# A change to a kernel

A Trainium2 kernel in Tile for eight cores. Each change is traced through the code before it is run; then its result is given, and at the end why.

## The inputs

From the reference program:

~~~python
kernel_name = 'mk_metaformer_d1_conv_nchw768_r4_2f63f2'
_drawn_inputs = setup_float32
def setup_float32(seed: int=0):
    np.random.seed(seed)
    _w = jnp.asarray
    def _rec_inputs():
        import jax
        import jax.numpy as jnp
        _gk = jax.random.key(0)
        x = -0.0002221 + 1 * jax.random.normal(jax.random.fold_in(_gk, 1), (8, 192, 16, 16), jnp.float32)
        return x
    x = _rec_inputs()
    def _L0_conv_setup():
        import jax, jax.numpy as jnp
        import numpy as np
        K = 7
        PAD = K // 2
        EPS = 1e-12
        def _offsets():
            offs = []
            offs += [(i, i) for i in range(K)]
            offs += [(i, K // 2) for i in range(K)]
            offs += [(i, K - 1 - i) for i in range(K)]
            offs += [(K // 2, i) for i in range(K)]
            return offs
        key = jax.random.key(0)
        k1, k2, k3 = jax.random.split(key, 3)
        B, C, H, W = (8, 192, 16, 16)
        OUT_C = 192
        feature = jax.random.normal(k1, (B, C, H, W), dtype=jnp.float32)
        conv_w = jax.random.normal(k2, (OUT_C, C + 4 * K), dtype=jnp.float32) * 0.02
        conv_b = jax.random.normal(k3, (OUT_C,), dtype=jnp.float32) * 0.02
        return {'feature': feature, 'conv_w': conv_w, 'conv_b': conv_b}
    _L0_conv_all = _L0_conv_setup()
    _L0_conv_in = {k: v for k, v in _L0_conv_all.items() if k in ('conv_w', 'conv_b')}
    del _L0_conv_all
    def _L0_ffn_setup():
        import jax, jax.numpy as jnp
        import numpy as np
        E = 8
        TOP_K = 2
        CAP_RATIO = 1.2
        key = jax.random.key(0)
        k1, k2, k3, k4 = jax.random.split(key, 4)
        B, L, D, H = (2, 512, 192, 512)
        x = jax.random.normal(k1, (B, L, D), dtype=jnp.float32)
        Wg = jax.random.normal(k2, (D, E), dtype=jnp.float32) * 0.02
        W1 = jax.random.normal(k3, (E, D, 2 * H), dtype=jnp.float32) * 0.02
        W2 = jax.random.normal(k4, (E, H, D), dtype=jnp.float32) * 0.02
        return {'x': x, 'Wg': Wg, 'W1': W1, 'W2': W2}
    _L0_ffn_all = _L0_ffn_setup()
    _L0_ffn_in = {k: v for k, v in _L0_ffn_all.items() if k in ('Wg', 'W1', 'W2')}
    del _L0_ffn_all
    return {'x': x, 'L0_conv_conv_w': _L0_conv_in['conv_w'], 'L0_conv_conv_b': _L0_conv_in['conv_b'], 'L0_ffn_Wg': _L0_ffn_in['Wg'], 'L0_ffn_W1': _L0_ffn_in['W1'], 'L0_ffn_W2': _L0_ffn_in['W2']}
def setup_float32(seed=0):
    import zlib
    import numpy as np
    out = dict(_drawn_inputs(seed))
    spreads = {}
    factors = {'L0_conv_conv_b': 2.894, 'L0_ffn_Wg': 5.361, 'L0_ffn_W1': 4.639, 'L0_ffn_W2': 4.642}
    for name, (base, spread) in spreads.items():
        noise = np.random.default_rng([zlib.crc32(name.encode()), seed]).standard_normal(out[name].shape)
        drawn = base * np.exp(spread * noise) if base else spread * noise
        out[name] = jnp.asarray(drawn.astype(out[name].dtype))
    for name, factor in factors.items():
        out[name] = (out[name] * factor).astype(out[name].dtype)
    return out
def setup_inputs():
    return {k: jnp.asarray(v).astype(jnp.bfloat16) for k, v in setup_float32(0).items()}
~~~

## The kernel

This version passes the check below.

~~~python
import numpy as np
import concourse.bass as bass
from concourse import mybir
from concourse.libnrt import PhysicalAddress, get_dma_mask_from_physical, logical_to_physical_core_id
F32 = mybir.dt.float32
BF16 = mybir.dt.bfloat16
U32 = mybir.dt.uint32
ALU = mybir.AluOpType
ACTF = mybir.ActivationFunctionType
POOL = mybir.EngineType.Pool
SP = mybir.EngineType.SP
ORDERED = {mybir.EngineType.PE, mybir.EngineType.DVE, mybir.EngineType.Activation, POOL}
B, C, HW = 8, 192, 256
E, H = 8, 512
CAP = 307
PAD = 52
S = 96
ND = 2
GROUPS = [list(range(8))]
def input_shard_spec():
    return {"x": (("core_a", "core_b", "hbm"), None, None, None)}
def offsets():
    K = 7
    o = [(i, i) for i in range(K)] + [(i, 3) for i in range(K)]
    o += [(i, K - 1 - i) for i in range(K)] + [(3, i) for i in range(K)]
    return [(r - 3, c - 3) for r, c in o]
def valid_table():
    t = np.zeros((128, 2, 28), np.float32)
    for blk in range(2):
        for p in range(128):
            h, w = divmod(blk * 128 + p, 16)
            for k, (dr, dc) in enumerate(offsets()):
                t[p, blk, k] = 0 <= h + dr < 16 and 0 <= w + dc < 16
    return t.reshape(128, 56)
def kernel(tc, ins, outs):
    nc = tc.nc
    x, out = ins["x"], outs[0]
    cw_d, cb_d = ins["L0_conv_conv_w"], ins["L0_conv_conv_b"]
    wg_d, w1_d, w2_d = ins["L0_ffn_Wg"], ins["L0_ffn_W1"], ins["L0_ffn_W2"]
    vt_d = nc.inline_tensor(valid_table(), name="valid_tab")
    with (
        tc.sbuf_pool(name="c", bufs=1) as cp,
        tc.sbuf_pool(name="wk", bufs=3) as wk,
        tc.psum_pool(name="ps", bufs=1) as ps,
        tc.manual_schedule(engines=ORDERED),
    ):
        def bank(i, shape, dtype, name):
            return ps.tile(shape, dtype, name=name, tag=f"b{i}")
        xc = cp.tile([96, 2, 256], BF16, name="xc")
        nc.sync.dma_start(xc[:], x[0].rearrange("(j p) h w -> p j (h w)", p=96))
        cw = cp.tile([96, 2, 220], BF16, name="cw")
        nc.scalar.dma_start(cw[:], cw_d.rearrange("(j p) c -> p j c", p=96))
        wcT = cp.tile([29, 192], BF16, name="wcT")
        nc.sync.dma_start(wcT[28:29, :], cb_d.rearrange("(a c) -> a c", a=1))
        vt = cp.tile([128, 2, 28], F32, name="vt")
        nc.sync.dma_start(vt[:], vt_d[:, :].rearrange("p (b k) -> p b k", b=2))
        w1, w2 = [], []
        def load_expert(e):
            a = cp.tile([128, 3, 512], BF16, name=f"w1_{e}")
            for hlf in range(2):
                nc.sync.dma_start(a[64 * hlf:64 * hlf + 64],
                                  w1_d[e, :, 512 * hlf:512 * hlf + 512].rearrange("(j p) f -> p j f", p=64))
            b = cp.tile([128, 4, 192], BF16, name=f"w2_{e}")
            nc.sync.dma_start(b[:], w2_d[e].rearrange("(p b) d -> p b d", b=4))
            w1.append(a)
            w2.append(b)
        wg = cp.tile([128, 2, 8], BF16, name="wg")
        load_expert(0)
        for e in range(1, E):
            load_expert(e)
            if e == 1:
                nc.sync.dma_start(wg[:, 0, :], wg_d[0:128, :])
                nc.sync.dma_start(wg[0:64, 1, :], wg_d[128:192, :])
        spin = cp.tile([1, 1], F32, name="spin")
        nc.vector.memset(spin[:], 0.0)
        nc.scalar.activation(spin[:], spin[:], ACTF.Silu)
        shift = cp.tile([128, 384], BF16, name="shift")
        nc.vector.memset(shift[:], 1.0)
        nc.gpsimd.affine_select(shift[:], shift[:], [[-1, 384]], ALU.is_equal, 0.0, base=128, channel_multiplier=1)
        ident = shift[:, 128:256]
        prods = cp.tile([96, 13, 2, PAD + 256], BF16, name="prods")
        nc.vector.memset(prods[:, :, :, 0:PAD], 0.0)
        neg1 = cp.tile([96, 96], BF16, name="neg1")
        nc.vector.memset(neg1[:], -1.0)
        cen = cp.tile([96, 96], BF16, name="cen")
        nc.vector.tensor_scalar(cen[:], ident[:96, :96], 192.0, -1.0, op0=ALU.mult, op1=ALU.add)
        ones = cp.tile([128, 256], BF16, name="ones")
        nc.vector.memset(ones[:], 1.0)
        mh = cp.tile([128, 4], F32, name="mh")
        nc.vector.memset(mh[:], -0.5)
        corrT = [cp.tile([29, 128], BF16, name=f"corrT{b}") for b in range(2)]
        for b in range(2):
            nc.vector.memset(corrT[b][:], 1.0)
        nc.gpsimd.memset(prods[:, :, :, PAD + 204:PAD + 256], 0.0)
        lo = cp.tile([128, 2, 256], BF16, name="lo")
        nc.gpsimd.memset(lo[:, :, 192:256], 0.0)
        iota8 = cp.tile([128, 8], F32, name="iota8")
        nc.gpsimd.iota(iota8[:], [[1, 8]], base=0, channel_multiplier=0, allow_small_or_imprecise_dtypes=True)
        def spin_pe(n, i):
            idle = bank(i, [128, 256], F32, "idle")
            for _ in range(n):
                nc.tensor.matmul(idle[:], ones[:, 0:128], ones[:], start=True, stop=True)
        cps = [bank(i, [96, 256], F32, f"cps{i}") for i in range(2)]
        for j in range(2):
            for i in range(2):
                nc.tensor.matmul(cps[j][:], (cen if i == j else neg1)[:], xc[:, i, :], start=(i == 0), stop=(i == 1))
        cc_ = cp.tile([96, 2, 256], BF16, name="cc_")
        nc.scalar.mul(cc_[:, 0, :], cps[0][:], 1.0 / 192)
        nc.vector.tensor_scalar(cc_[:, 1, :], cps[1][:], 1.0 / 192, None, op0=ALU.mult)
        for j in range(2):
            nc.scalar.activation(prods[:, 12, j, PAD:PAD + 256], cps[j][:], ACTF.Square, scale=1.0 / 192)
        WT = cp.tile([96, 2, 192], BF16, name="WT")
        wps = bank(3, [96, 2, 192], BF16, "wps")
        for oj in range(2):
            for j in range(2):
                nc.tensor.transpose(wps[:, j, 96 * oj:96 * oj + 96], cw[:, oj, 96 * j:96 * j + 96], ident[:96, :96])
        nc.scalar.copy(WT[:], wps[:])
        wcps = bank(4, [28, 192], BF16, "wcps")
        for oj in range(2):
            nc.tensor.transpose(wcps[:, 96 * oj:96 * oj + 96], cw[:, oj, 192:220], ident[:96, :96])
        X = [bank(i, [128, 192], F32, f"X{i}") for i in (2, 6)]
        for blk in range(2):
            for j in range(2):
                nc.tensor.matmul(X[blk][:, 96 * j:96 * j + 96], xc[:, j, 128 * blk:128 * blk + 128], ident[:96, :96],
                                 start=(j == 0), stop=True, skip_group_check=True)
        R0 = bank(5, [128, 4], F32, "R0")
        def window(k, n0, j):
            return prods[:, k, j, PAD + n0:PAD + n0 + 128]
        for blk in range(2):
            for j in range(2):
                nc.tensor.matmul(R0[:, 2 + blk:3 + blk], xc[:, j, 128 * blk:128 * blk + 128], ones[:96, 0:1],
                                 start=(j == 0), stop=(j == 1))
        for blk in range(2):
            for j in range(2):
                nc.tensor.matmul(R0[:, blk:blk + 1], window(12, 128 * blk, j), ones[:96, 0:1],
                                 start=(j == 0), stop=(j == 1))
        offs = offsets()
        flat = [dr * 16 + dc for dr, dc in offs]
        half = [(o, s) for o, s in enumerate(flat) if s > 0]
        index = {dd: o for o, dd in enumerate(offs)}
        pooled = [2, 5]
        def product(k):
            o, s = half[k]
            eng = nc.gpsimd if k in pooled else nc.vector
            eng.tensor_tensor(prods[:, k, :, PAD:PAD + 256 - s], cc_[:, :, 0:256 - s], cc_[:, :, s:256], ALU.mult)
        corr = [bank(1, [128, 28], F32, "corr0"), bank(5, [128, 28], F32, "corr1")]
        def product_sums(k, blk):
            o, s = half[k]
            neg = index[(-offs[o][0], -offs[o][1])]
            for col, n0 in ((o, 128 * blk), (neg, 128 * blk - s)):
                for j in range(2):
                    nc.tensor.matmul(corr[blk][:, col:col + 1], window(k, n0, j), ones[:96, 0:1],
                                     start=(j == 0), stop=(j == 1))
        def centre_sums(blk):
            for j in range(2):
                nc.tensor.matmul(corr[blk][:, 3:28:7], window(12, 128 * blk, j), ones[:96, 0:4],
                                 start=(j == 0), stop=(j == 1))
        order = [k for k in range(12) if k not in pooled]
        product(pooled[0])
        for k in order[:4]:
            product(k)
        pw = cp.tile([128, 2, 2], F32, name="pw")
        rq = cp.tile([128, 2, 2], F32, name="rq")
        nc.vector.tensor_scalar(pw[:, 0, :], R0[:, 0:2], 1.0 / 192, 1e-6, op0=ALU.mult, op1=ALU.add)
        nc.vector.tensor_copy(pw[:, 1, :], R0[:, 0:2])
        nc.gpsimd.tensor_tensor(rq[:].rearrange("p a b -> p (a b)"), pw[:].rearrange("p a b -> p (a b)"), mh[:],
                                ALU.pow)
        nm = cp.tile([128, 2], F32, name="nm")
        nc.vector.tensor_scalar(nm[:], R0[:, 2:4], -1.0 / 192, None, op0=ALU.mult)
        product(pooled[1])
        for k in order[4:8]:
            product(k)
        r = rq[:, 0, :]
        q = cp.tile([128, 2, 1], F32, name="q")
        qb = cp.tile([128, 2], BF16, name="qb")
        nrm = cp.tile([128, 2], F32, name="nrm")
        qv = cp.tile([128, 2, 28], F32, name="qv")
        nc.vector.scalar_tensor_tensor(q[:, :, 0], r, 1e12, rq[:, 1, :], ALU.mult, ALU.min)
        nc.vector.tensor_tensor(nrm[:], r, nm[:], ALU.mult)
        nc.vector.tensor_copy(qb[:], q[:, :, 0])
        product(order[8])
        nc.vector.tensor_tensor(qv[:], vt[:], q[:].to_broadcast([128, 2, 28]), ALU.mult)
        product(order[9])
        wsp = bank(3, [128, 192], F32, "wsp")
        for j in range(2):
            nc.tensor.matmul(wsp[:], ones[:96, 0:128], WT[:, j, :], start=(j == 0), stop=(j == 1))
        WX = bank(0, [128, 2, 192], F32, "WX")
        for blk in range(2):
            for j in range(2):
                nc.tensor.matmul(WX[:, blk, :], xc[:, j, 128 * blk:128 * blk + 128], WT[:, j, :],
                                 start=(j == 0), stop=(j == 1))
        centre_sums(0)
        for k in order[:5] + pooled[:1]:
            product_sums(k, 0)
        centre_sums(1)
        for k in order[:3]:
            product_sums(k, 1)
        ws = cp.tile([128, 192], F32, name="ws")
        nc.scalar.copy(ws[:], wsp[:])
        nc.scalar.copy(wcT[0:28, :], wcps[:])
        rwx = [cp.tile([128, 192], F32, name=f"rwx{b}") for b in range(2)]
        rws = [cp.tile([128, 192], F32, name=f"rws{b}") for b in range(2)]
        for blk in range(2):
            nc.scalar.mul(rwx[blk][:], WX[:, blk, :], rq[:, 0, blk:blk + 1])
            nc.scalar.mul(rws[blk][:], ws[:], nrm[:, blk:blk + 1])
            nc.gpsimd.tensor_tensor(rwx[blk][:], rwx[blk][:], rws[blk][:], ALU.add)
        for k in order[5:8]:
            product_sums(k, 0)
        qh = cp.tile([128, 2, 28], F32, name="qh")
        def shifted_q(blk, i):
            qs = bank(i, [128, 28], F32, "qs")
            for o, s in enumerate(flat):
                cross = s > 0 if blk == 0 else s < 0
                near = 128 + s
                far = s if blk == 0 else 256 + s
                nc.tensor.matmul(qs[:, o:o + 1], shift[:, near:near + 128], qb[:, blk:blk + 1], start=True,
                                 stop=not cross, skip_group_check=True)
                if cross:
                    nc.tensor.matmul(qs[:, o:o + 1], shift[:, far:far + 128], qb[:, 1 - blk:2 - blk], start=False,
                                     stop=True, skip_group_check=True)
            nc.vector.tensor_tensor(qh[:, blk, :], qs[:], qv[:, blk, :], ALU.mult)
        shifted_q(0, 7)
        for k in order[8:] + pooled[1:]:
            product_sums(k, 0)
        acc = cp.tile([128, 2, 192], F32, name="acc")
        st = cp.tile([128, 2, 6], F32, name="st")
        mv = cp.tile([128, 2, 2], F32, name="mv")
        r2 = [cp.tile([128, 1], F32, name=f"r2{b}") for b in range(2)]
        nmr = cp.tile([128, 2, 1], F32, name="nmr")
        xln = cp.tile([128, 2, 192], F32, name="xln")
        hh = [cp.tile([128, 256], BF16, name=f"hh{b}") for b in range(2)]
        xT = cp.tile([128, 3, 256], BF16, name="xT")
        lT = cp.tile([128, 2, 256], BF16, name="lT")
        corrm = [cp.tile([128, 28], BF16, name=f"corrm{b}") for b in range(2)]
        def corr_scale(blk):
            nc.vector.tensor_tensor(corrm[blk][:], corr[blk][:], qh[:, blk, :], ALU.mult)
        def corr_turn(blk):
            cT = bank(4 - blk, [28, 128], BF16, "cT")
            nc.tensor.transpose(cT[:], corrm[blk][:], ident)
            nc.scalar.copy(corrT[blk][0:28, :], cT[:])
        def corr_conv(blk):
            nc.tensor.matmul(X[blk][:], corrT[blk][:], wcT[:], start=False, stop=True, skip_group_check=True)
        def y_sum(blk):
            nc.vector.tensor_tensor(acc[:, blk, :], X[blk][:], rwx[blk][:], ALU.add)
        def y_stats(blk):
            nc.vector.bn_stats(st[:, blk, :], acc[:, blk, :])
            y_var(blk)
        def y_var(blk):
            nc.vector.bn_aggr(mv[:, blk, :], st[:, blk, :])
            nc.vector.tensor_scalar(r2[blk][:], mv[:, blk, 1:2], 1e-5, None, op0=ALU.add)
            nc.gpsimd.tensor_tensor(r2[blk][:], r2[blk][:], mh[:, 0:1], ALU.pow)
        def normalize(blk):
            for cols, src in ((slice(0, 192), slice(0, 192)), (slice(192, 256), slice(0, 64))):
                nc.vector.tensor_scalar(hh[blk][:, cols], acc[:, blk, src], mv[:, blk, 0:1], r2[blk][:],
                                        op0=ALU.subtract, op1=ALU.mult)
        def to_channels(blk, i):
            xTp = bank(i, [128, 3, 128], BF16, "xTp")
            for j in range(3):
                nc.tensor.transpose(xTp[:, j, :], hh[blk][:, 64 * j:64 * j + 128], ident)
            nc.vector.tensor_copy(xT[:, :, 128 * blk:128 * blk + 128], xTp[:])
        def low_parts(blk):
            nc.vector.scalar_tensor_tensor(nmr[:, blk, :], mv[:, blk, 0:1], -1.0, r2[blk][:], ALU.mult, ALU.mult)
            nc.scalar.activation(xln[:, blk, :], acc[:, blk, :], ACTF.Identity, bias=nmr[:, blk, :],
                                 scale=r2[blk][:])
            nc.gpsimd.tensor_tensor(lo[:, blk, 0:192], xln[:, blk, :], hh[blk][:, 0:192], ALU.subtract)
        def low_to_channels(blk):
            lTp = bank(5 + blk, [128, 2, 128], BF16, "lTp")
            for j in range(2):
                nc.tensor.transpose(lTp[:, j, :], lo[:, blk, 128 * j:128 * j + 128], ident)
            nc.scalar.copy(lT[:, :, 128 * blk:128 * blk + 128], lTp[:])
        nc.gpsimd.memset(wg[64:128, 1, :], 0.0)
        below = cp.tile([8, 8], BF16, name="below")
        nc.gpsimd.memset(below[:], 2.0)
        nc.gpsimd.affine_select(below[:], below[:], [[1, 8]], ALU.is_gt, 0.0, base=0, channel_multiplier=-1)
        tri = cp.tile([128, 128], BF16, name="tri")
        nc.gpsimd.memset(tri[:], 2.0)
        nc.gpsimd.affine_select(tri[:], tri[:], [[1, 128]], ALU.is_ge, 0.0, base=0, channel_multiplier=-1)
        nc.gpsimd.affine_select(tri[:], tri[:], [[1, 128]], ALU.not_equal, 1.0, base=0, channel_multiplier=-1)
        twos = cp.tile([128, 128], BF16, name="twos")
        nc.gpsimd.memset(twos[:], 2.0)
        slots = cp.tile([128, S], BF16, name="slots")
        nc.gpsimd.iota(slots[:], [[2, S]], base=1, channel_multiplier=0, allow_small_or_imprecise_dtypes=True)
        pid = nc.gpsimd.partition_id()
        lower = cp.tile([8, 1, 128], BF16, name="lower")
        nc.gpsimd.tensor_copy(lower[:], below[:, bass.ds(pid, 1)].unsqueeze(2).to_broadcast([8, 1, 128]))
        lgs = cp.tile([128, 2, 8], F32, name="lgs")
        mx = cp.tile([128, 2, 8], F32, name="mx")
        mi = cp.tile([128, 2, 8], U32, name="mi")
        mif = cp.tile([128, 2, 2, 1], F32, name="mif")
        oh = cp.tile([128, 4, 8], BF16, name="oh")
        ohv = oh[:].rearrange("p (b k) e -> p b (k e)", b=2)
        mine = cp.tile([1, 16], BF16, name="mine")
        every = cp.tile([8, 16], BF16, name="every")
        ohw = cp.tile([128, 4, 8], F32, name="ohw")
        wt = cp.tile([128, 2, 8], F32, name="wt")
        def logits():
            lg = bank(7, [128, 2, 8], F32, "lg")
            for blk in range(2):
                cols = slice(128 * blk, 128 * blk + 128)
                for j in range(2):
                    nc.tensor.matmul(lg[:, blk, :], xT[:, 2 * j, cols], wg[:, j, :], start=(j == 0), stop=False)
                for j in range(2):
                    nc.tensor.matmul(lg[:, blk, :], lT[:, j, cols], wg[:, j, :], start=False, stop=(j == 1))
            return lg
        def route(lg):
            nc.vector.tensor_copy(lgs[:], lg[:])
            for blk in range(2):
                nc.vector.max(mx[:, blk, :], lgs[:, blk, :])
            for blk in range(2):
                nc.vector.max_index(mi[:, blk, :], mx[:, blk, :], lgs[:, blk, :])
            nc.vector.tensor_copy(mif[:].rearrange("p b k o -> p b (k o)"), mi[:, :, 0:2])
            nc.vector.tensor_tensor(oh[:], iota8[:].unsqueeze(1).to_broadcast([128, 4, 8]),
                                    mif[:].rearrange("p b k o -> p (b k) o").to_broadcast([128, 4, 8]), ALU.is_equal)
        def counts():
            cntp = bank(7, [1, 16], F32, "cntp")
            for blk in range(2):
                nc.tensor.matmul(cntp[:], ones[:, 0:1], ohv[:, blk, :], start=(blk == 0), stop=(blk == 1))
            nc.scalar.copy(mine[:], cntp[:])
            with tc.collective(replica_groups=GROUPS, shared_outs=[every[:]], sems=1, stream="cnt") as cc:
                (recv,) = cc.sems
                inc = cc.remote_dma_broadcast_einops(every[:], mine[:], remote_sem=recv, repeat="R p f -> S (R p) f")
                cc.wait_inc(recv, inc, acquire=[every[:]])
        def route_weights():
            dd = cp.tile([128, 2, 1], F32, name="dd")
            nc.gpsimd.tensor_tensor(dd[:], mx[:, :, 0:1], mx[:, :, 1:2], ALU.subtract)
            th = cp.tile([128, 2, 1], F32, name="th")
            nc.scalar.activation(th[:], dd[:], ACTF.Tanh, scale=0.5)
            w12 = cp.tile([128, 2, 2, 1], F32, name="w12")
            nc.gpsimd.tensor_scalar(w12[:, :, 0, :], th[:], 0.5, 0.5, op0=ALU.mult, op1=ALU.add)
            nc.gpsimd.tensor_scalar(w12[:, :, 1, :], th[:], -0.5, 0.5, op0=ALU.mult, op1=ALU.add)
            nc.gpsimd.tensor_tensor(ohw[:], oh[:], w12[:].rearrange("p b k o -> p (b k) o").to_broadcast([128, 4, 8]),
                                    ALU.mult)
        rank = cp.tile([128, 2, 16], F32, name="rank")
        ranks = cp.tile([128, 2, 8], F32, name="ranks")
        wtb = cp.tile([128, 2, 8], BF16, name="wtb")
        flag = cp.tile([1, 1], U32, name="flag")
        def rank_tokens():
            rk = bank(7, [128, 2, 16], F32, "rk")
            for blk in range(2):
                nc.tensor.matmul(rk[:, blk, :], tri[:], ohv[:, blk, :], start=True, stop=(blk == 0))
                if blk:
                    nc.tensor.matmul(rk[:, blk, :], twos[:], ohv[:, 0, :], start=False, stop=True)
            nc.vector.tensor_copy(rank[:], rk[:])
            nc.vector.tensor_tensor(ranks[:], rank[:, :, 0:8], rank[:, :, 8:16], ALU.add)
        def overflow_flag():
            n8 = cp.tile([1, 8], F32, name="n8")
            top = cp.tile([1, 8], F32, name="top")
            nc.vector.tensor_tensor(n8[:], mine[:, 0:8], mine[:, 8:16], ALU.add)
            nc.vector.max(top[:], n8[:])
            nc.vector.tensor_copy(flag[:], top[:, 0:1])
        def capacity():
            low = bank(7, [128, 16], F32, "low")
            nc.tensor.matmul(low[:], lower[:, 0, :], every[:], start=True, stop=True)
            pos = cp.tile([128, 2, 16], F32, name="pos")
            nc.vector.tensor_tensor(pos[:], rank[:], low[:].unsqueeze(1).to_broadcast([128, 2, 16]), ALU.add)
            kw = cp.tile([128, 2, 16], F32, name="kw")
            nc.vector.scalar_tensor_tensor(kw[:], pos[:], float(2 * CAP - 1),
                                           ohw[:].rearrange("p (b k) e -> p b (k e)", b=2), ALU.is_le, ALU.mult)
            nc.vector.tensor_tensor(wt[:], kw[:, :, 0:8], kw[:, :, 8:16], ALU.add)
            nc.vector.tensor_copy(wtb[:], wt[:])
        fin = cp.tile([128, 2, 192], BF16, name="fin")
        oT = cp.tile([96, 2, 256], BF16, name="oT")
        land = cp.tile([96, 8, 2, 256], BF16, name="land")
        acts, ups = {}, {}
        def up_mm(e, parts, rhs, n, banks):
            ups[e] = []
            for (h0, h1), (gi, ui) in zip(parts, banks):
                g = bank(gi, [128, h1 - h0, n], F32, "g")
                u = bank(ui, [128, h1 - h0, n], F32, "u")
                ups[e].append((h0, h1, g, u))
                for hb in range(h0, h1):
                    for j in range(3):
                        for hlf, dst in ((1, u), (0, g)):
                            pp = slice(64 * hlf, 64 * hlf + 64)
                            nc.tensor.matmul(dst[:, hb - h0, :], w1[e % E][pp, (j + hlf) % 3, hb:512:4], rhs(pp, j),
                                             start=(j == 0), stop=(j == 2), tile_position=(64 * hlf, 0))
            acts[e] = wk.tile([128, 4, n], BF16, name="act", tag=f"act{n}", bufs=4)
        def silu(e):
            for i, (h0, h1, g, u) in enumerate(ups[e]):
                n = u.shape[2]
                sg = wk.tile([128, h1 - h0, n], BF16, name="sg", tag=f"sg{n}", bufs=4)
                nc.scalar.activation(sg[:], u[:], ACTF.Silu)
                ups[e][i] = (h0, h1, g, sg)
        def mult(e):
            for h0, h1, g, sg in ups.pop(e):
                nc.vector.tensor_tensor(acts[e][:, h0:h1, :], g[:], sg[:], ALU.mult)
        def up_all(d, gi, ui):
            cols = slice(128 * (d // E), 128 * (d // E) + 128)
            up_mm(d, [(0, 4)], lambda pp, j: xT[pp, j, cols], 128, [(gi, ui)])
        def down_all(d, y):
            for hb in range(4):
                nc.tensor.matmul(y, acts[d][:, hb, :], w2[d % E][:, hb, :], start=(hb == 0), stop=(hb == 3))
        pick = [cp.tile([128, 2, S], BF16, name=f"pick{e}") for e in range(E)]
        xg, put, outp = {}, {}, []
        def pick_slots(e):
            for blk in range(2):
                nc.vector.tensor_scalar(pick[e][:, blk, :], slots[:], ranks[:, blk, e:e + 1], None, op0=ALU.is_equal)
        def gather(e):
            xp = bank(2, [128, 3, S], F32, "xp")
            for j in range(3):
                for blk in range(2):
                    nc.tensor.matmul(xp[:, j, :], hh[blk][:, 64 * j:64 * j + 128], pick[e][:, blk, :],
                                     start=(blk == 0), stop=(blk == 1))
            pp = bank(7, [S, 2, 128], BF16, "pp")
            for blk in range(2):
                nc.tensor.transpose(pp[:, blk, :], pick[e][:, blk, :], ident)
            xg[e] = wk.tile([128, 3, S], BF16, name="xg", tag="xg", bufs=3)
            nc.vector.tensor_copy(xg[e][:], xp[:])
            put[e] = wk.tile([S, 2, 128], BF16, name="put", tag="put", bufs=4)
            nc.scalar.copy(put[e][:], pp[:])
        def up(e, parts=1):
            i = e % 2
            if parts == 1:
                up_mm(e, [(0, 4)], lambda pp, j: xg[e][pp, j, :], S, [(i, 3 + i)])
            else:
                up_mm(e, [(0, 2), (2, 4)], lambda pp, j: xg[e][pp, j, :], S, [(i, 3 + i), (1 - i, 4 - i)])
        yps, yss = {}, {}
        def down(e, half=None):
            d0, d1 = (0, 192) if half is None else (96 * half, 96 * half + 96)
            if not half:
                yss[e] = wk.tile([S, 192], BF16, name="ys", tag="ys", bufs=3)
                ws = wk.tile([S, 1], F32, name="ws", tag="ws", bufs=3)
                yps[e] = ws
            y = bank(5, [S, 256], F32, "y")
            if not half:
                for blk in range(2):
                    nc.tensor.matmul(y[:, 200:201], pick[e][:, blk, :], wtb[:, blk, e:e + 1],
                                     start=(blk == 0), stop=(blk == 1))
            for hb in range(4):
                nc.tensor.matmul(y[:, 0:d1 - d0], acts[e][:, hb, :], w2[e][:, hb, d0:d1],
                                 start=(hb == 0), stop=(hb == 3))
            if not half:
                nc.scalar.copy(yps[e][:], y[:, 200:201])
            nc.scalar.mul(yss[e][:, d0:d1], y[:, 0:d1 - d0], yps[e][:])
        def scatter(e, half=None):
            d = slice(0, 192) if half is None else slice(96 * half, 96 * half + 96)
            if not outp:
                outp.append(bank(6, [128, 2, 192], F32, "outp"))
            for blk in range(2):
                nc.tensor.matmul(outp[0][:, blk, d], put[e][:, blk, :], yss[e][:, d],
                                 start=(e == ND and blk == 0), stop=(e == E - 1), skip_group_check=True)
        ov = out.rearrange("b (j p) h w -> p b j (h w)", p=96)
        def finish(j, i):
            d = slice(96 * j, 96 * j + 96)
            nc.vector.tensor_tensor(fin[:, :, d], outp[0][:, :, d], acc[:, :, d], ALU.add)
            oTp = bank(i, [96, 2, 128], BF16, "oTp")
            for blk in range(2):
                nc.tensor.transpose(oTp[:, blk, :], fin[:, blk, d], ident)
            nc.scalar.copy(oT[:, j, :], oTp[:].rearrange("p b n -> p (b n)"))
        def give():
            with tc.collective(replica_groups=GROUPS, shared_outs=[land[:]], sems=2, stream="out") as cc:
                for arm in tc.SwitchCoreId([POOL, SP], n=128):
                    rank_ = arm.logical % 8
                    root = logical_to_physical_core_id(arm.logical - rank_, arm.node_id_4)
                    pa = PhysicalAddress.from_phys(root, node_id=arm.node_id_4)
                    mask = get_dma_mask_from_physical(arm.pa.phys, root)
                    if rank_:
                        for j in range(2):
                            cc.remote_dma(land[:, rank_, j, :], oT[:, j, :], remote_sem=cc.sems[j], pid=pa.pnc,
                                          routing_id=pa.rid, dma_engine_mask=mask)
                    else:
                        cc.wait_entry_barrier(synchronizes=[land[:]])
                        n = sum(get_dma_mask_from_physical(
                            logical_to_physical_core_id(arm.logical + k, arm.node_id_4), root).bit_count()
                            for k in range(1, 8))
                        for j in range(2):
                            nc.sync.dma_start(ov[:, 0, j, :], oT[:, j, :])
                            cc.wait_inc(cc.sems[j], n, acquire=[land[:, :, j, :]])
                            nc.sync.dma_start(ov[:, 1:8, j, :], land[:, 1:8, j, :])
        corr_scale(0)
        for k in order[3:6] + pooled[:1]:
            product_sums(k, 1)
        corr_turn(0)
        shifted_q(1, 3)
        corr_conv(0)
        y_sum(0)
        for k in order[6:] + pooled[1:]:
            product_sums(k, 1)
        corr_scale(1)
        spin_pe(2, 7)
        y_stats(0)
        corr_turn(1)
        spin_pe(2, 7)
        corr_conv(1)
        spin_pe(3, 7)
        normalize(0)
        y_sum(1)
        nc.vector.bn_stats(st[:, 1, :], acc[:, 1, :])
        to_channels(0, 7)
        spin_pe(3, 4)
        y_var(1)
        low_parts(0)
        up_all(0, 0, 3)
        silu(0)
        normalize(1)
        to_channels(1, 7)
        low_to_channels(0)
        up_all(1, 1, 4)
        low_parts(1)
        mult(0)
        silu(1)
        up_all(8, 2, 3)
        mult(1)
        low_to_channels(1)
        silu(8)
        lg = logits()
        up_all(9, 0, 4)
        route(lg)
        mult(8)
        silu(9)
        counts()
        rank_tokens()
        route_weights()
        mult(9)
        pick_slots(2)
        pick_slots(3)
        yd = cp.tile([128, 4, 192], F32, name="yd")
        for i, d in enumerate((0, 1, 8, 9)):
            y = bank(5 + i % 2, [128, 192], F32, "yd")
            down_all(d, y[:])
            nc.scalar.copy(yd[:, i, :], y[:])
        gather(2)
        gather(3)
        pick_slots(4)
        up(2)
        silu(2)
        mult(2)
        gather(4)
        pick_slots(5)
        up(3)
        silu(3)
        overflow_flag()
        capacity()
        mult(3)
        tmp = cp.tile([128, 192], F32, name="tmp")
        for i, d in enumerate((0, 1, 8, 9)):
            nc.gpsimd.tensor_scalar(tmp[:], yd[:, i, :], wt[:, d // E, d % E:d % E + 1], None, op0=ALU.mult)
            nc.gpsimd.tensor_tensor(acc[:, d // E, :], acc[:, d // E, :], tmp[:], ALU.add)
        for e in range(4, E - 1):
            down(e - 2)
            if e + 1 < E:
                gather(e + 1)
            if e > 4:
                scatter(e - 3)
            if e + 2 < E:
                pick_slots(e + 2)
            up(e)
            silu(e)
            mult(e)
        more = nc.values_load(flag[0:1, 0:1], engines=[mybir.EngineType.PE, mybir.EngineType.DVE,
                                                       mybir.EngineType.Activation], min_val=0, max_val=256)
        down(E - 3)
        scatter(E - 4)
        up(E - 1, parts=2)
        with tc.If(more > S):
            wo = cp.tile([128, 2, 8], F32, name="wo")
            nc.vector.scalar_tensor_tensor(wo[:], ranks[:], float(2 * S), wt[:], ALU.is_gt, ALU.mult)
            for blk in range(2):
                for e in range(ND, E):
                    pass
        silu(E - 1)
        mult(E - 1)
        down(E - 2)
        scatter(E - 3)
        down(E - 1, 0)
        down(E - 1, 1)
        scatter(E - 2)
        scatter(E - 1, 0)
        finish(0, 3)
        scatter(E - 1, 1)
        finish(1, 4)
        give()
~~~

## The check

Each version is built for the chip and then run in the instruction-level simulator with its race detector on. The run must end, and the outputs must be finite and agree with the reference within bounds. A version can fail by a data race, a semaphore race, a deadlock, NaN or inf, wrong values, a read of memory that it has not written, or a refusal by the build. The simulator fills memory that was never written with NaN and refuses most reads of bytes that still belong to an earlier tile. Tile gives a tile its slot at its first write; tiles of one tag take their slots in the order in which the code first writes them, while other ready work may be reordered; a deadlock over slots is found when the kernel is built. The race detector takes semaphore waits and drains, with what follows from them, as order. Queue order serves between TensorE's matmuls and transposes, except in the row-tile case below; on another engine it does not order a compute instruction's write after an earlier compute instruction's read, whatever the distance. It also counts as data races, when nothing orders them, two engines on one PSUM bank and 32-partition quadrant, reads included; two matmuls from different row tiles of one tiling mode into one bank and quadrant; and two Pool instructions in which different Q7 cores both read or both write the same 16 partitions, the cores being counted from each operand's start partition. A wait on an engine's compute instruction covers its earlier compute instructions. Most reads of SBUF or PSUM bytes last written under another tensor's name are refused, padding included.

## Change 1, to the kernel above

~~~diff
--- before.py
+++ after.py
@@ -10,11 +10,12 @@
 POOL = mybir.EngineType.Pool
 SP = mybir.EngineType.SP
 ORDERED = {mybir.EngineType.PE, mybir.EngineType.DVE, mybir.EngineType.Activation, POOL}
+BRANCH = {mybir.EngineType.PE, mybir.EngineType.DVE, mybir.EngineType.Activation}
 B, C, HW = 8, 192, 256
 E, H = 8, 512
 CAP = 307
 PAD = 52
-S = 96
+S = 64
 ND = 2
 GROUPS = [list(range(8))]
 def input_shard_spec():
@@ -250,6 +251,7 @@
             nc.vector.tensor_scalar(r2[blk][:], mv[:, blk, 1:2], 1e-5, None, op0=ALU.add)
             nc.gpsimd.tensor_tensor(r2[blk][:], r2[blk][:], mh[:, 0:1], ALU.pow)
         def normalize(blk):
+            nc.vector.scalar_tensor_tensor(nmr[:, blk, :], mv[:, blk, 0:1], -1.0, r2[blk][:], ALU.mult, ALU.mult)
             for cols, src in ((slice(0, 192), slice(0, 192)), (slice(192, 256), slice(0, 64))):
                 nc.vector.tensor_scalar(hh[blk][:, cols], acc[:, blk, src], mv[:, blk, 0:1], r2[blk][:],
                                         op0=ALU.subtract, op1=ALU.mult)
@@ -259,7 +261,6 @@
                 nc.tensor.transpose(xTp[:, j, :], hh[blk][:, 64 * j:64 * j + 128], ident)
             nc.vector.tensor_copy(xT[:, :, 128 * blk:128 * blk + 128], xTp[:])
         def low_parts(blk):
-            nc.vector.scalar_tensor_tensor(nmr[:, blk, :], mv[:, blk, 0:1], -1.0, r2[blk][:], ALU.mult, ALU.mult)
             nc.scalar.activation(xln[:, blk, :], acc[:, blk, :], ACTF.Identity, bias=nmr[:, blk, :],
                                  scale=r2[blk][:])
             nc.gpsimd.tensor_tensor(lo[:, blk, 0:192], xln[:, blk, :], hh[blk][:, 0:192], ALU.subtract)
@@ -358,7 +359,6 @@
                                            ohw[:].rearrange("p (b k) e -> p b (k e)", b=2), ALU.is_le, ALU.mult)
             nc.vector.tensor_tensor(wt[:], kw[:, :, 0:8], kw[:, :, 8:16], ALU.add)
             nc.vector.tensor_copy(wtb[:], wt[:])
-        fin = cp.tile([128, 2, 192], BF16, name="fin")
         oT = cp.tile([96, 2, 256], BF16, name="oT")
         land = cp.tile([96, 8, 2, 256], BF16, name="land")
         acts, ups = {}, {}
@@ -385,7 +385,7 @@
             for h0, h1, g, sg in ups.pop(e):
                 nc.vector.tensor_tensor(acts[e][:, h0:h1, :], g[:], sg[:], ALU.mult)
         def up_all(d, gi, ui):
-            cols = slice(128 * (d // E), 128 * (d // E) + 128)
+            cols = slice(128 * (d // E % 2), 128 * (d // E % 2) + 128)
             up_mm(d, [(0, 4)], lambda pp, j: xT[pp, j, cols], 128, [(gi, ui)])
         def down_all(d, y):
             for hb in range(4):
@@ -414,39 +414,35 @@
                 up_mm(e, [(0, 4)], lambda pp, j: xg[e][pp, j, :], S, [(i, 3 + i)])
             else:
                 up_mm(e, [(0, 2), (2, 4)], lambda pp, j: xg[e][pp, j, :], S, [(i, 3 + i), (1 - i, 4 - i)])
-        yps, yss = {}, {}
-        def down(e, half=None):
-            d0, d1 = (0, 192) if half is None else (96 * half, 96 * half + 96)
-            if not half:
-                yss[e] = wk.tile([S, 192], BF16, name="ys", tag="ys", bufs=3)
-                ws = wk.tile([S, 1], F32, name="ws", tag="ws", bufs=3)
-                yps[e] = ws
-            y = bank(5, [S, 256], F32, "y")
-            if not half:
+        yss = {}
+        def down(e, i=5):
+            y = bank(i, [S, 256], F32, "y")
+            for hb in range(4):
+                nc.tensor.matmul(y[:, 0:192], acts[e][:, hb, :], w2[e][:, hb, :], start=(hb == 0), stop=(hb == 3))
+            yss[e] = wk.tile([S, 192], BF16, name="ys", tag="ys", bufs=3)
+            nc.scalar.mul(yss[e][:], y[:, 0:192], wslot[:, e:e + 1])
+        wslot = cp.tile([S, E], F32, name="wslot")
+        def slot_weights(e0, e1):
+            wp = bank(7, [S, E], F32, "wp")
+            for e in range(e0, e1):
                 for blk in range(2):
-                    nc.tensor.matmul(y[:, 200:201], pick[e][:, blk, :], wtb[:, blk, e:e + 1],
+                    nc.tensor.matmul(wp[:, e:e + 1], pick[e][:, blk, :], wtb[:, blk, e:e + 1],
                                      start=(blk == 0), stop=(blk == 1))
-            for hb in range(4):
-                nc.tensor.matmul(y[:, 0:d1 - d0], acts[e][:, hb, :], w2[e][:, hb, d0:d1],
-                                 start=(hb == 0), stop=(hb == 3))
-            if not half:
-                nc.scalar.copy(yps[e][:], y[:, 200:201])
-            nc.scalar.mul(yss[e][:, d0:d1], y[:, 0:d1 - d0], yps[e][:])
-        def scatter(e, half=None):
-            d = slice(0, 192) if half is None else slice(96 * half, 96 * half + 96)
+            nc.scalar.copy(wslot[:, e0:e1], wp[:, e0:e1])
+        def scatter(e):
             if not outp:
-                outp.append(bank(6, [128, 2, 192], F32, "outp"))
-            for blk in range(2):
-                nc.tensor.matmul(outp[0][:, blk, d], put[e][:, blk, :], yss[e][:, d],
-                                 start=(e == ND and blk == 0), stop=(e == E - 1), skip_group_check=True)
+                outp.append(bank(6, [96, 2, 256], F32, "outp"))
+            for j in range(2):
+                nc.tensor.matmul(outp[0][:, j, :], yss[e][:, 96 * j:96 * j + 96],
+                                 put[e][:].rearrange("s b n -> s (b n)"), start=(e == ND and j == 0),
+                                 stop=(e == E - 1), skip_group_check=True)
+        accb = cp.tile([128, 2, 192], BF16, name="accb")
+        def scatter_acc():
+            for j in range(2):
+                for blk in range(2):
+                    nc.tensor.matmul(outp[0][:, j, 128 * blk:128 * blk + 128], accb[:, blk, 96 * j:96 * j + 96], ident,
+                                     start=False, stop=False, skip_group_check=True)
         ov = out.rearrange("b (j p) h w -> p b j (h w)", p=96)
-        def finish(j, i):
-            d = slice(96 * j, 96 * j + 96)
-            nc.vector.tensor_tensor(fin[:, :, d], outp[0][:, :, d], acc[:, :, d], ALU.add)
-            oTp = bank(i, [96, 2, 128], BF16, "oTp")
-            for blk in range(2):
-                nc.tensor.transpose(oTp[:, blk, :], fin[:, blk, d], ident)
-            nc.scalar.copy(oT[:, j, :], oTp[:].rearrange("p b n -> p (b n)"))
         def give():
             with tc.collective(replica_groups=GROUPS, shared_outs=[land[:]], sems=2, stream="out") as cc:
                 for arm in tc.SwitchCoreId([POOL, SP], n=128):
@@ -490,83 +486,97 @@
         spin_pe(3, 4)
         y_var(1)
         low_parts(0)
+        dense = [e + E * blk for blk in range(2) for e in range(ND)]
         up_all(0, 0, 3)
+        normalize(1)
+        low_parts(1)
         silu(0)
-        normalize(1)
         to_channels(1, 7)
         low_to_channels(0)
         up_all(1, 1, 4)
-        low_parts(1)
         mult(0)
+        low_to_channels(1)
         silu(1)
         up_all(8, 2, 3)
+        lg = logits()
+        route(lg)
+        up_all(9, 0, 4)
+        silu(8)
         mult(1)
-        low_to_channels(1)
-        silu(8)
-        lg = logits()
-        up_all(9, 0, 4)
-        route(lg)
-        mult(8)
-        silu(9)
         counts()
         rank_tokens()
+        silu(9)
+        pick_slots(2)
+        mult(8)
         route_weights()
+        yd = cp.tile([128, 4, 192], F32, name="yd")
+        def dense_down(i):
+            y = bank(5 + i % 2, [128, 192], F32, "yd")
+            down_all(dense[i], y[:])
+            nc.scalar.copy(yd[:, i, :], y[:])
+        dense_down(0)
+        dense_down(1)
+        gather(2)
         mult(9)
-        pick_slots(2)
         pick_slots(3)
-        yd = cp.tile([128, 4, 192], F32, name="yd")
-        for i, d in enumerate((0, 1, 8, 9)):
-            y = bank(5 + i % 2, [128, 192], F32, "yd")
-            down_all(d, y[:])
-            nc.scalar.copy(yd[:, i, :], y[:])
-        gather(2)
+        dense_down(2)
+        dense_down(3)
         gather(3)
         pick_slots(4)
         up(2)
         silu(2)
+        gather(4)
         mult(2)
-        gather(4)
+        capacity()
         pick_slots(5)
         up(3)
         silu(3)
-        overflow_flag()
-        capacity()
         mult(3)
         tmp = cp.tile([128, 192], F32, name="tmp")
-        for i, d in enumerate((0, 1, 8, 9)):
+        for i, d in enumerate(dense):
             nc.gpsimd.tensor_scalar(tmp[:], yd[:, i, :], wt[:, d // E, d % E:d % E + 1], None, op0=ALU.mult)
             nc.gpsimd.tensor_tensor(acc[:, d // E, :], acc[:, d // E, :], tmp[:], ALU.add)
         for e in range(4, E - 1):
+            if e == 4:
+                slot_weights(2, 5)
             down(e - 2)
-            if e + 1 < E:
-                gather(e + 1)
+            gather(e + 1)
+            slot_weights(e + 1, e + 2)
             if e > 4:
                 scatter(e - 3)
             if e + 2 < E:
                 pick_slots(e + 2)
+            if e == 5:
+                overflow_flag()
             up(e)
             silu(e)
             mult(e)
-        more = nc.values_load(flag[0:1, 0:1], engines=[mybir.EngineType.PE, mybir.EngineType.DVE,
-                                                       mybir.EngineType.Activation], min_val=0, max_val=256)
+        more = nc.values_load(flag[0:1, 0:1], engines=sorted(BRANCH, key=str), min_val=0, max_val=256)
         down(E - 3)
         scatter(E - 4)
         up(E - 1, parts=2)
+        down(E - 2)
+        scatter(E - 3)
+        silu(E - 1)
+        mult(E - 1)
         with tc.If(more > S):
             wo = cp.tile([128, 2, 8], F32, name="wo")
             nc.vector.scalar_tensor_tensor(wo[:], ranks[:], float(2 * S), wt[:], ALU.is_gt, ALU.mult)
             for blk in range(2):
                 for e in range(ND, E):
-                    pass
-        silu(E - 1)
-        mult(E - 1)
-        down(E - 2)
-        scatter(E - 3)
-        down(E - 1, 0)
-        down(E - 1, 1)
+                    d = 2 * E + E * blk + e
+                    up_all(d, 0, 3)
+                    silu(d)
+                    mult(d)
+                    y = bank(2, [128, 192], F32, "yo")
+                    down_all(d, y[:])
+                    nc.vector.scalar_tensor_tensor(acc[:, blk, :], y[:], wo[:, blk, e:e + 1], acc[:, blk, :],
+                                                   ALU.mult, ALU.add)
+        nc.scalar.copy(accb[:], acc[:])
+        down(E - 1, 2)
+        scatter_acc()
         scatter(E - 2)
-        scatter(E - 1, 0)
-        finish(0, 3)
-        scatter(E - 1, 1)
-        finish(1, 4)
+        scatter(E - 1)
+        nc.scalar.copy(oT[:, 0, :], outp[0][:, 0, :])
+        nc.vector.tensor_copy(oT[:, 1, :], outp[0][:, 1, :])
         give()
~~~

### Trace

1. The diff, in order.
 - `BRANCH` names PE, DVE and Activation. `S` goes from 96 to 64, which reshapes `slots`, `pick`, `xg`, `put` and `ys`.
 - `nmr` moves from `low_parts` to `normalize`.
 - `fin` goes. `up_all` takes its columns by `d // E % 2`.
 - `down` loses its halves and takes a bank. The new `slot_weights` writes `wp` in bank 7 and `wslot` in SBUF.
 - `scatter` writes `outp` as [96, 2, 256] in bank 6. `accb` and `scatter_acc` replace `finish`.
 - The main sequence is reordered: logits and route earlier, `capacity()` before `up(3)`, `overflow_flag()` at e == 5.
 - The loop gains `slot_weights` calls.
 - The `tc.If` body is filled in and moved after `mult(E - 1)`. The tail copies `outp` to `oT`.

2. `S = 64`. `slots` holds 1, 3, ..., 127, exact in BF16. `ranks` for an assigned token is 2·position + 1, so position 63 gives 127 and matches the last slot. Position 64 gives 129, which `ranks > 128` catches in `wo`. The two ranges meet without a gap or an overlap.

3. `nmr`. `normalize(0)` precedes `low_parts(0)`, and `normalize(1)` now precedes `low_parts(1)`. Each `nmr[:, blk, :]` is written on DVE before ACT reads it as a bias, and Tile places the cross-engine wait. `hh[blk]` is also written in `normalize`, before the `lo` subtraction reads it. This closes.

4. `scatter`. The output is 2·256·4 = 2048 bytes, one bank. The only start is at e = 2, j = 0. It clears the bits of the whole bank on quadrants 0 to 2, as the Trainium skill's page "PSUM — Partial Sum Buffer" states for a first matmul. Then j = 1 finds clear bits and overwrites, and later experts add. `scatter_acc` adds `accb` transposed through `ident`, at columns whose bits are set. The lhsT shapes [64, 96] and [128, 96] agree with rhs [64, 256] and [128, 128]. The arithmetic holds.

5. The `tc.If` body. For blk = 0, e = 2, d = 18: 18 // 8 % 2 = 0 and 18 % 8 = 2. For blk = 1, e = 7, d = 31: 3 % 2 = 1 and 7. Banks 0 and 3 were last used by `up(7, parts=2)`, whose readers `silu(7)` and `mult(7)` come before the `If`. Bank 2 was last `xp` of `gather(7)`, already copied. The `act128` tag has four slots whose readers, the dense downs, come earlier. All instructions there run on the three engines that load `more`.

6. The new `wp` tile. Does bank 7 free itself in time in each trip? Bank 7 is tag `b7` with one slot, so each tile there waits for the readers of the one before. Both PE and Activation are in `ORDERED`, under `tc.manual_schedule`, so each keeps program order.
 Relevant lines: in `gather`, `pp = bank(7, [S, 2, 128], BF16, "pp")`, and its only reader, on ACT, `nc.scalar.copy(put[e][:], pp[:])`. In `slot_weights`, `wp = bank(7, [S, E], F32, "wp")`, written by PE.
 So `wp` for expert e + 1 cannot be written until ACT has done the copy into `put[e + 1]`.

7. The `put` slots: `tag="put", bufs=4`. A slot is freed by the last reader, the `scatter` of that expert. First writes in order: `gather(2)`, `gather(3)`, `gather(4)` before the loop give three.

8. Trip e = 4. `slot_weights(2, 5)` takes bank 7 after `low`, which DVE read in `capacity()`. `down(2)` follows. `gather(5)` puts `pp` in bank 7 after `wslot` is copied, and `put[5]` takes the fourth slot. `slot_weights(5, 6)` waits for that copy, which has a slot, so it proceeds. `if e > 4` is false, so no scatter is issued. Four `put` tiles are live: 2, 3, 4, 5.

9. Trip e = 5. PE order is `down(3)`, `gather(6)`, `slot_weights(6, 7)`, then `scatter(2)`.
 - `gather(6)` on PE: `xp` in bank 2, then transposes into `pp` in bank 7. These complete.
 - ACT copy into `put[6]`: this is the fifth tile of the tag, so it needs the slot of `put[2]`, still unread. Its only reader is `scatter(2)`.
 - `slot_weights(6, 7)` on PE: the matmul into `wp` needs bank 7, held by `pp` of `gather(6)` until that ACT copy reads it.
 - `scatter(2)` on PE stands after that matmul in program order.
 Hence ACT's copy waits for `scatter(2)`, `scatter(2)` waits behind the `wp` matmul, and the `wp` matmul waits for ACT's copy. This is a closed cycle.

10. Can something break the cycle? Might `put[2]` be freed earlier? The only call of `scatter` before this is none: the loop condition `if e > 4` makes `scatter(2)` the first, and `put[2]` is read nowhere else. Might PE pass `wp`? PE is listed in `ORDERED`, and the skill's reordering concerns only weight loads. Could `put[6]` use another slot? Four slots hold 2, 3, 4 and 5, and the scatters of 3, 4 and 5 come later still.

11. Why did this not bite before the change? There, after `gather(6)` PE went straight to `scatter(2)`; the old `down` formed the slot weight in bank 5 at column 200. The `put[6]` copy on ACT could wait for `scatter(2)` harmlessly, because nothing on PE in between needed bank 7. The constant `bufs=4` was sufficient then, with zero margin, and the new bank-7 user between the two lines consumes the freedom.

12. Remaining places. `xg` has three slots; `gather(5)` reuses that of `xg[2]`, read by `up(2)` earlier. `ys` has three slots: `down(2)`, `down(3)`, `down(4)` fit before reuse. `overflow_flag()` writes `flag` before `values_load`. `wslot` columns are written before each `down` reads them. No earlier refusal shows: new scalars and PSUM operands are on ACT, DVE or PE, and the SBUF growth is small against the removed `fin` and the shrunken tiles.

13. Weighing. The single fault found is the slot cycle of steps 6 to 10. It depends on no data and no timing, since both engines are held to program order, and a cycle over slots is found when the kernel is built, before any value is computed. The forecast is a deadlock at the fifth `put` tile, with PE stopped at the `wp` matmul of `slot_weights(6, 7)`.

Verdict before the run: it deadlocks (chance of passing: 4 in 100).

### Result

The version deadlocked.

~~~text
concourse.bass_interp.DeadlockException: Deadlock detected!
Tile wp_967 (needed by I-968, InstMatmult from kernel.py::429) is waiting for a slot of tag 'b7' of pool 'ps' (bufs=1); all of that tag's slots are held by pp_960.
Tile put_965 (needed by I-966, InstTensorCopy from kernel.py::410) is waiting for a slot of tag 'put' (without tag= or offset=, a tile's tag is its name) of pool 'wk' (bufs=4); all of that tag's slots are held by put_755, put_784, put_829, put_908.
If the tiles on a line above must be live at the same time, raise bufs= for their tag or give some of them another tag.
Core 0, ins I-969, InstMatmult from kernel.py::429 deadlocked waiting for instruction I-968, InstMatmult from kernel.py::429 to start in instruction I-969
Core 0, ins I-970, InstTensorCopy from kernel.py::431 deadlocked waiting for instruction I-969, InstMatmult from kernel.py::429 to complete in instruction I-970
Core 0, ins I-970, InstTensorCopy from kernel.py::431 deadlocked waiting for instruction I-966, InstTensorCopy from kernel.py::410 to start in instruction I-970
Core 0, ins I-972, InstMatmult from kernel.py::436 deadlocked waiting for instruction I-969, InstMatmult from kernel.py::429 to start in instruction I-972
Core 0, ins I-973, InstMatmult from kernel.py::436 deadlocked waiting for instruction I-972, InstMatmult from kernel.py::436 to start in instruction I-973
Core 0, ins I-983, InstMatmult from kernel.py::375 deadlocked waiting for instruction I-973, InstMatmult from kernel.py::436 to start in instruction I-983
Core 0, ins I-984, InstMatmult from kernel.py::375 deadlocked waiting for instruction I-983, InstMatmult from kernel.py::375 to start in instruction I-984
Core 0, ins I-985, InstMatmult from kernel.py::375 deadlocked waiting for instruction I-984, InstMatmult from kernel.py::375 to start in instruction I-985
Core 0, ins I-986, InstMatmult from kernel.py::375 deadlocked waiting for instruction I-984, InstMatmult from concourse/kernel
~~~

## Trying a fix

Step 9 found it: `wp_967` waits for `b7`, held by `pp_960`, whose copy into `put_965` finds four `put` slots held. A fifth slot frees that copy before `scatter(2)` and keeps the new order; moving `slot_weights` would also serve. The message's end is cut.

~~~diff
--- before.py
+++ after.py
@@ -407,5 +407,5 @@
             xg[e] = wk.tile([128, 3, S], BF16, name="xg", tag="xg", bufs=3)
             nc.vector.tensor_copy(xg[e][:], xp[:])
-            put[e] = wk.tile([S, 2, 128], BF16, name="put", tag="put", bufs=4)
+            put[e] = wk.tile([S, 2, 128], BF16, name="put", tag="put", bufs=5)
             nc.scalar.copy(put[e][:], pp[:])
         def up(e, parts=1):
~~~

With five slots `put[6]` is written without waiting, bank 7 is released and PE reaches `scatter(2)`. `put[7]` then takes the slot that this scatter freed in the trip before. The extra slot costs 512 bytes per partition, which fits. The risk is a fault hidden so far: the filled `tc.If` body, likely entered with a mean of 64 assignments per expert, or the new accumulation in `outp`. Both agree on paper. Chance of passing: 85 in 100.

The patched version passed the check.

The run confirms the slot cycle and that five `put` slots suffice, with `xg` and `ys` left at three; the patched version was not run on a chip. The patch cures the fault for the check. It adds no order and gives up 512 bytes per partition, with every part of the change kept. Calling `slot_weights(e + 1, e + 2)` after `scatter(e - 3)` is another place to mend; no run tested it.

## Why change 1 failed

The rule that decides is that a slot passes on only after its tile's last reader, while PE keeps program order; it comes from the message and from `ORDERED`. Before the change `scatter(e - 3)` followed `gather(e + 1)` directly on PE, and the slot weight was formed in bank 5, so nothing between them needed bank 7 and four `put` slots were enough.

On a chip. The build stops while the instructions are being ordered, so no program exists and nothing reaches a chip.

The trace in hindsight. The forecast was right. Step 9 decided it, with steps 6 and 7 supplying the two tags and step 8 the four live tiles. Steps 4 and 5, on the accumulation in `outp` and the filled `tc.If` body, agree with the pass of the patched version, and so do step 12's three slots for `xg` and `ys`. No second fault was named, and none showed.

To carry over. When a step that may have to wait for a slot of one tag is inserted on an ordered engine before the consumer that frees another tag's slots, ask whether the slot it waits for is released only by an instruction that needs a slot of that other tag, and count that tag's live tiles at the inserted point, trip by trip.
